# A change to a kernel

A Trainium2 kernel in Tile for eight cores. Each change is traced through the code before it is run; then its result is given, and at the end why.

## The inputs

From the reference program:

~~~python
kernel_name = 'mk_decoder_postln_d1_seqx_r4_c0ace6'
~~~

The reference program's inputs, by name, type and shape, before any split over the cores:

~~~text
x: bfloat16 [4, 512, 256]
ctx_512: bfloat16 [4, 1024, 128]
L0_attn_Wq: bfloat16 [256, 1024]
L0_attn_Wk: bfloat16 [256, 1024]
L0_attn_Wv: bfloat16 [256, 1024]
L0_attn_Wo: bfloat16 [1024, 256]
L0_attn_bo: bfloat16 [256]
L0_xattn_Wk: bfloat16 [256, 256]
L0_xattn_bk: bfloat16 [256]
L0_xattn_Wq: bfloat16 [256, 256]
L0_xattn_bq: bfloat16 [256]
L0_xattn_Wv: bfloat16 [256, 256]
L0_xattn_bv: bfloat16 [256]
L0_xattn_Wck: bfloat16 [128, 256]
L0_xattn_bck: bfloat16 [256]
L0_xattn_Wcq: bfloat16 [256, 256]
L0_xattn_bcq: bfloat16 [256]
L0_xattn_Wcv: bfloat16 [128, 256]
L0_xattn_bcv: bfloat16 [256]
L0_xattn_Wp: bfloat16 [256, 256]
L0_xattn_bp: bfloat16 [256]
L0_ffn_w1: bfloat16 [1024, 256]
L0_ffn_conv_w: bfloat16 [1024, 1, 3]
L0_ffn_conv_b: bfloat16 [1024]
L0_ffn_w2: bfloat16 [256, 1024]
~~~

## The kernel

This version passes the check below. Parts that the changes do not touch are left out, as marked.

~~~python
# ... lines 1 to 3 stand in the diff
import concourse.tile as tile
from concourse import mybir
from concourse.libnrt import (
    PhysicalAddress,
    get_dma_mask_from_physical,
    logical_to_physical_core_id,
)
BF = mybir.dt.bfloat16
F16 = mybir.dt.float16
F32 = mybir.dt.float32
ALU = mybir.AluOpType
ACTF = mybir.ActivationFunctionType
AX = mybir.AxisListType
PE, DVE, POOL, SP, ACT = (
    mybir.EngineType.PE,
    mybir.EngineType.DVE,
    mybir.EngineType.Pool,
    mybir.EngineType.SP,
    mybir.EngineType.Activation,
)
NARM = 512
MAGIC = 1536.0
def input_shard_spec():
    return {}
def _peer(arm, dst_rank):
    base = arm.logical - arm.logical % 8
    phys = logical_to_physical_core_id(base + dst_rank, arm.node_id_4)
# ... lines 31 to 36 stand in the diff
    e0[0, :] = 1.0
    hm = np.zeros((128, 8), np.float32)
    for h in range(8):
        hm[16 * h : 16 * h + 16, h] = 1.0
    masks = np.zeros((2, 128, 2, 64), np.float32)
    i = np.arange(64)[:, None]
    c = np.arange(64)[None, :]
    for p in range(2):
        masks[p, :64, 0] = i <= c
        masks[p, 64:, 0] = i <= c + p - 1
        masks[p, :64, 1] = i <= c - p
        masks[p, 64:, 1] = i <= c
    bf = ml_dtypes.bfloat16
    return np.concatenate([ident, e0, hm], 1).astype(bf), masks.reshape(2, 128, 128).astype(bf)
def kernel(tc, ins, outs):
    nc = tc.nc
    out = outs[0]
    G = [list(range(8))]
# ... lines 55 to 70 stand in the diff
        b_ac, p_ac = pid_ac // 2, pid_ac % 2
        def load_xk(a, s):
            eng, b_, p_ = ((nc.sync, b_sp, p_sp), (nc.scalar, b_ac, p_ac))[s]
            src = xv[bass.ds(b_, 1), bass.ds(p_ if s == 0 else 1 - p_, 1), a]
            eng.dma_start(out=xk[a][64 * s : 64 * s + 64], in_=src.squeeze(0).squeeze(0))
        cst = t_([128, 264], BF, "cst")
        nc.scalar.dma_start(out=cst[:], in_=ctab[:, :])
        def wload(eng, pid, name, key):
            w = t_([128, 2, 512], BF, name)
            eng.dma_start(
                out=w[:],
                in_=ins[key][:, :].rearrange("(k p) n -> p k n", p=128)[:, :, bass.ds((pid % 2) * 512, 512)],
# ... lines 83 to 92 left out
        nc.gpsimd.dma_start(
            out=msk[:].rearrange("p a b -> p (a b)"), in_=mtab[bass.ds(pid_pl % 2, 1)].squeeze(0)
        )
        wo = t_([128, 4, 256], BF, "wo")
        nc.sync.dma_start(
            out=wo[:],
            in_=ins["L0_attn_Wo"][:, :].rearrange("(c k p) n -> c p k n", c=2, p=128)[bass.ds(p_sp, 1)].squeeze(0),
        )
        ctx_sb = t_([128, 8, 128], BF, "ctx_sb")
        nc.sync.dma_start(
            out=ctx_sb[:],
            in_=ins["ctx_512"][:, :, :].rearrange("b (k p) d -> b p k d", p=128)[bass.ds(b_sp, 1)].squeeze(0),
        )
        xo = t_([128, 2, 256], BF, "xo")
        nc.gpsimd.dma_start(
            out=xo[:],
            in_=ins["x"][:, :, :]
            .rearrange("b (t i two) d -> b two i t d", two=2, i=128)[bass.ds(pid_pl // 2, 1), bass.ds(pid_pl % 2, 1)]
            .squeeze(0)
            .squeeze(0),
        )
        bob = t_([128, 256], BF, "bob")
        nc.gpsimd.dma_start(out=bob[:], in_=ins["L0_attn_bo"][:].partition_broadcast(128))
        bias = t_([128, 6, 2], BF, "bias")
        for i, nm in enumerate(["bcq", "bq", "bck", "bk", "bv", "bcv"]):
            nc.gpsimd.dma_start(out=bias[:, i, :], in_=ins[f"L0_xattn_{nm}"][:].rearrange("(g p) -> p g", p=128))
        bpb = t_([128, 256], BF, "bpb")
        nc.gpsimd.dma_start(out=bpb[:], in_=ins["L0_xattn_bp"][:].partition_broadcast(128))
        wck = t_([128, 256], BF, "wck")
        nc.sync.dma_start(out=wck[:], in_=ins["L0_xattn_Wck"][:, :])
        wcv = t_([128, 256], BF, "wcv")
        nc.sync.dma_start(out=wcv[:], in_=ins["L0_xattn_Wcv"][:, :])
        def wload2(eng, name, key):
            w = t_([128, 2, 256], BF, name)
            eng.dma_start(out=w[:], in_=ins[key][:, :].rearrange("(k p) n -> p k n", p=128))
            return w
        wcq = wload2(nc.sync, "wcq", "L0_xattn_Wcq")
        wq2 = wload2(nc.sync, "wq2", "L0_xattn_Wq")
        wk2 = wload2(nc.sync, "wk2", "L0_xattn_Wk")
        wv2 = wload2(nc.sync, "wv2", "L0_xattn_Wv")
        wp = wload2(nc.sync, "wp", "L0_xattn_Wp")
        w1b = t_([128, 256], BF, "w1b")
        nc.sync.dma_start(out=w1b[:], in_=ins["L0_ffn_w1"][bass.ds(pid_sp * 128, 128), :])
        w2b = t_([128, 2, 128], BF, "w2b")
        nc.sync.dma_start(
            out=w2b[:],
            in_=ins["L0_ffn_w2"][:, :].rearrange("(o p) h -> p o h", p=128)[:, :, bass.ds(pid_sp * 128, 128)],
        )
        cwb = t_([128, 3], BF, "cwb")
        nc.sync.dma_start(
            out=cwb[:], in_=ins["L0_ffn_conv_w"][:, :, :].rearrange("h a t -> h (a t)")[bass.ds(pid_sp * 128, 128), :]
        )
        rcv1 = [t_([128, 256], BF, f"rcv1_{t}") for t in range(2)]
        x1Tp = [t_([128, 2, 128], BF, f"x1Tp{t}") for t in range(2)]
        W = t_([128, 257, 2], BF, "W")
        wall = t_([128, 8, 1024], BF, "wall")
        wsr = t_([128, 8, 2], F32, "wsr")
# ... lines 150 to 155 stand in the diff
            nc.vector.memset(PD[i][:, :, 0:64], 0.0)
        V = [t_([128, 8, 65], BF, f"V{k}") for k in range(4)]
        for k in range(4):
            nc.vector.memset(V[k][:, :, 64:65], 1.0)
        for t in range(2):
            nc.vector.memset(Gt[t][:], 0.0)
        nc.vector.memset(W[:], 0.0)
        mhalf = t_([128, 2], F32, "mhalf")
        nc.gpsimd.memset(mhalf[:], -0.5)
        Vc = [t_([128, 2, 16, 17], BF, f"Vc{k}") for k in range(4)]
# ... lines 166 to 170 left out
        ones32 = t_([128, 128], F32, "ones32")
        nc.gpsimd.memset(ones32[:], 1.0)
        cbp = t_([128, 1024], BF, "cbp")
        nc.gpsimd.memset(cbp[:], 0.0)
        nc.gpsimd.dma_start(out=cbp[0:1, :], in_=ins["L0_ffn_conv_b"][None, :])
        ident = cst[:, 0:128]
        e0 = cst[:, 128:256]
        hm = cst[:, 256:264]
        hmB = t_([128, 8, 128], BF, "hmB")
        nc.gpsimd.tensor_copy(out=hmB[:], in_=hm.rearrange("p (h o) -> p h o", o=1).to_broadcast([128, 8, 128]))
        ident16 = t_([128, 128], F16, "ident16")
        nc.gpsimd.tensor_copy(out=ident16[:], in_=ident)
        cnt = {"F": 0, "D": 0}
        def nextP(kind):
            cnt[kind] += 1
            bufs = PF if kind == "F" else PD
            return bufs[cnt[kind] % len(bufs)]
# ... lines 188 to 195 stand in the diff
            s_rcv1 = cc.sems[0:2]
            s_x1 = cc.sems[2:4]
# ... lines 198 to 203 stand in the diff
                    pnc, rid, mask = _peer(arm, r ^ 1)
                    for o, i, sem in parts_fn(r):
                        cc.remote_dma(o, i, remote_sem=sem, pid=pnc, routing_id=rid, dma_engine_mask=mask)
            def psS(name="S"):
                return ps.tile([128, 2, 512], F32, name=name, tag="S")
            def psO(shape, name="O"):
                return ps.tile(shape, F32, name=name, tag="O", bufs=2)
            def psT(shape, dt, name="T"):
                return ps.tile(shape, dt, name=name, tag="T", bufs=2)
            def vcopy(o, i):
# ... lines 214 to 216 left out
            def warm(n):
                st = psT([128, 512], F32, "warm")
                for i in range(n):
                    nc.tensor.matmul(st[:], wz[:, 0:128], wz[:], start=True, stop=True)
            bgq = []
            def bg(n):
                for g in list(bgq):
# ... lines 224 to 230 left out
                    n -= 1 if cost is None else cost
# ... lines 232 to 238 left out
            def drain_until(key):
                while key not in done:
# ... lines 241 to 247 left out
            def step(score, kind, scale, pvs, n_bg, mask=None):
                st = psS()
                score(st)
                if kind == "F":
                    P = nextP("F")
                    nc.scalar.activation(
                        out=P[:].rearrange("p a b -> p (a b)"),
                        in_=st[:].rearrange("p a b -> p (a b)"),
                        func=ACTF.Exp,
                        scale=scale,
                    )
                else:
                    P = nextP("D")
                    nc.scalar.activation(
                        out=P[:, :, 64:128],
                        in_=st[:].rearrange("p a (h c) -> p (a h) c", h=8),
                        func=ACTF.Exp,
                        scale=scale,
# ... lines 266 to 271 left out
                if mask is not None:
                    def apply(P):
                        if kind == "F":
                            v = P[:, :, 0:64]
                            m = mask.rearrange("p (o c) -> p o c", o=1).to_broadcast([128, 8, 64])
                        else:
                            v = P[:, :, 64:128].rearrange("p (a s h) c -> p a s h c", a=2, s=2)
                            m = mask
                        if kind == "F":
                            nc.vector.tensor_tensor(out=v, in0=v, in1=m, op=ALU.mult)
                        else:
                            for a in range(2):
                                nc.vector.tensor_tensor(out=v[:, a], in0=v[:, a], in1=m, op=ALU.mult)
                    pend.append((now[0] + 1, apply, P))
                    lag += 1
                pend.extend([(now[0] + lag, f, P) for f in pvs])
                now[0] += 1
                return P
            def flush(upto=1 << 30):
                todo = [e for e in pend if e[0] <= upto]
                pend[:] = [e for e in pend if e[0] > upto]
                for _, f, P in sorted(todo, key=lambda e: e[0]):
                    f(P)
# ... lines 295 to 297 left out
            def make_xT(a):
                tp = psT([128, 2, 256], BF)
                for k in range(2):
                    for kt in range(2):
                        nc.tensor.transpose(
                            tp[:, kt, k * 128 : k * 128 + 128], xk[a][:, k, kt * 128 : kt * 128 + 128], ident
                        )
                vcopy(xT[a][:], tp[:])
            def proj_bank(a, w, dst, bank, ce, st):
                for j in range(2):
                    hp = 2 * bank + j
                    for kt in range(2):
                        nc.tensor.matmul(
                            st[:, j], w[:, kt, hp * 128 : hp * 128 + 128], xT[a][:, kt], start=kt == 0, stop=kt == 1
                        )
                ce(dst[:, 2 * bank : 2 * bank + 2], st[:])
            def qflat(a):
                return QT[a][:].rearrange("p h k s i -> p h (k s i)")
            def projv(kb, ce):
                a, k = kb // 2, kb % 2
                st = psT([128, 512], F32, "projv")
                for kt in range(2):
                    nc.tensor.matmul(
                        st[:], xT[a][:, kt, k * 128 : k * 128 + 128], wv[:, kt], start=kt == 0, stop=kt == 1
                    )
                ce(V[kb][:, :, 0:64], st[:].rearrange("p (h d) -> p h d", h=8))
            Rall = t_([128, 96], F32, "Rall")
            def mask4(m, n):
                return m.rearrange("p (s o) c -> p s o c", o=1).to_broadcast([128, n, 4, 64])
            def l1_score(s, kb, t):
                def score(st):
                    for hp in range(4):
                        for h in range(2):
                            nc.tensor.matmul(
                                st[:, h, hp * 128 : hp * 128 + 128],
                                KT[kb // 2][64 * h : 64 * h + 64, hp, (kb % 2) * 128 : (kb % 2) * 128 + 128],
                                QT[t][64 * h : 64 * h + 64, hp, :, s, :],
                                start=hp == 0,
                                stop=hp == 3,
                            )
                return score
            def l1_diag_score(t):
                def score(st):
                    for hp in range(4):
                        for h in range(2):
                            nc.tensor.matmul(
                                st[:, h].rearrange("p (s x c) -> p s x c", s=2, x=4)[:, :, hp, :],
# ... lines 345 to 351 left out
            def l1_pv(P, key, kb, s, first, last):
                if first:
                    Oc[key] = [psO([128, 4, 65]) for _ in range(2)]
                O = Oc[key]
# ... lines 356 to 364 left out
            def l1_norm(key):
                s, t = key
                O = Oc[key]
# ... lines 368 to 387 left out
            def ln_stats(z, name):
                st6 = work.tile([128, 6], F32, name=f"st{name}")
                mv = work.tile([128, 2], F32, name=f"mv{name}")
                rs = work.tile([128, 1], F32, name=f"rs{name}")
                nc.vector.bn_stats(out=st6[:], in_=z)
                nc.vector.bn_aggr(out=mv[:], in_=st6[:])
                nc.vector.tensor_scalar(out=mv[:, 1:2], in0=mv[:, 1:2], scalar1=1e-5, scalar2=None, op0=ALU.add)
                nc.gpsimd.tensor_tensor(out=rs[:], in0=mv[:, 1:2], in1=mhalf[:, 0:1], op=ALU.pow)
                return mv, rs
            def ln_apply(o, z, mv, rs):
                nc.vector.tensor_scalar(
                    out=o, in0=z, scalar1=mv[:, 0:1], scalar2=rs[:], op0=ALU.subtract, op1=ALU.mult
                )
            def transpose2(src):
                tp = psT([128, 2, 128], BF)
# ... lines 403 to 405 left out
            def g_qproj(wt, bi, t, qz):
                st = psT([128, 2, 128], F32, "q")
# ... lines 408 to 426 left out
            def g_l1(key, On):
                s, t = key
                yield from later(2)
                tp = psT([128, 4, 128], BF)
# ... lines 431 to 436 left out
                acc = psT([128, 256], F32, "acc")
                for hp in range(4):
                    nc.tensor.matmul(acc[:], OT[:, hp], wo[:, hp], start=hp == 0, stop=hp == 3)
                if s == 1:
# ... lines 441 to 443 left out
                    cc.wait_inc(s_rcv1[t], 16, acquire=[rcv1[t][:]])
# ... lines 445 to 447 left out
                mv, rs = ln_stats(zz[t][:], "1")
# ... lines 449 to 454 left out
                tp = transpose2(x1b)
                vcopy(x1To[t][:], tp[:])
                send(lambda r: [(x1Tp[t][:], x1To[t][:], s_x1[t])])
                cc.wait_inc(s_x1[t], 16, acquire=[x1Tp[t][:]])
# ... lines 459 to 469 left out
            def ctx_half(i, ce=vcopy):
                tp = psT([128, 512], BF)
# ... lines 472 to 474 left out
            def ctx_k(g, i, act=False):
                st = psT([128, 512], F32, "kc")
# ... lines 477 to 483 left out
            def ctx_v(k2, ce=vcopy):
                st = psT([128, 2, 256], F32, "vc")
                for i in range(2):
                    kb = 2 * k2 + i
# ... lines 488 to 509 left out
            bpv = t_([128, 256], F32, "bpv")
# ... lines 511 to 516 left out
            def g_bpv():
                st = psT([128, 256], F32, "bpv")
# ... lines 519 to 577 left out
            def l2_norm(O, t, base, first):
# ... lines 579 to 582 left out
                dst = yc if first else ys
# ... lines 584 to 586 left out
            def out_proj(src, lag):
                tp = transpose2(src[:].rearrange("p h d -> p (h d)"))
# ... lines 589 to 592 left out
                acc = psT([128, 256], F32, "accp")
# ... lines 594 to 596 left out
            def g_cross_out(t):
                yield from later(3)
                acc = yield from out_proj(yc[t], 1)
# ... lines 600 to 607 left out
            def l2_pv(P, key, vmat, h0, n, first, last):
                if first:
                    Oc[key] = psO([128, 16, 17])
                O = Oc[key]
# ... lines 612 to 629 left out
            def g_kv2(t):
# ... lines 631 to 640 left out
                for g in range(2):
                    st = psT([128, 256], F32, "k2")
# ... lines 643 to 650 left out
                for i in range(2):
                    st = psT([128, 256], F32, "v2")
# ... lines 653 to 683 left out
            wmean = t_([128, 2], F32, "wmean")
# ... lines 685 to 689 left out
            def g_wsum():
# ... lines 691 to 694 left out
                inc = cc.remote_dma_broadcast_einops(wsr[:], wsum[:], remote_sem=s_ws, repeat="R p f -> S p R f")
                cc.wait_inc(s_ws, inc, acquire=[wsr[:]])
                yield
            def g_ffn_weights():
                tot = psT([128, 16], F32, "tot")
# ... lines 700 to 720 left out
                for i in range(2):
                    nc.vector.scalar_tensor_tensor(
# ... lines 723 to 727 left out
                        op1=ALU.subtract,
                    )
                yield
                for j in range(3):
                    nc.vector.tensor_scalar(
                        out=wtap[:, j], in0=wqi[0][:], scalar1=cwb[:, j : j + 1], scalar2=None, op0=ALU.mult
                    )
                yield
                yield from later(2)
                tp = psT([128, 8, 128], BF)
                for kt in range(2):
                    for j in range(3):
                        nc.tensor.transpose(tp[:, kt * 3 + j], wtap[:, j, kt * 128 : kt * 128 + 128], ident)
                for dt_ in range(2):
                    nc.tensor.transpose(tp[:, 6 + dt_], wqi[1][:, dt_ * 128 : dt_ * 128 + 128], ident)
                vcopy(wmine[:], tp[:].rearrange("p a b -> p (a b)"))
                inc = cc.remote_dma_broadcast_einops(wall[:], wmine[:], remote_sem=s_wall, repeat="R p f -> S p R f")
                cc.wait_inc(s_wall, inc, acquire=[wall[:]])
# ... lines 746 to 748 left out
            def g_l2_out(t, lag):
                acc = yield from out_proj(ys[t], lag)
                z = work.tile([128, 256], F32, name="z2")
                nc.vector.tensor_tensor(out=z[:], in0=acc[:], in1=x1p[t][:], op=ALU.add)
                mv, rs = ln_stats(z[:], "2")
                zc = work.tile([128, 256], F32, name="zc")
                nc.vector.tensor_scalar(out=zc[:], in0=z[:], scalar1=mv[:, 0:1], scalar2=None, op0=ALU.subtract)
                am = work.tile([128, 5], F32, name="am")
                nc.gpsimd.tensor_scalar(
                    out=am[:, 1:2], in0=rs[:], scalar1=mv[:, 1:2], scalar2=1e-5, op0=ALU.mult, op1=ALU.mult
                )
                nc.vector.tensor_reduce(
                    out=am[:, 0:1], in_=zc[:], axis=AX.X, op=ALU.max, apply_absolute_value=True
                )
                yield
                yield from later(3 * lag)
                nc.vector.tensor_scalar(
                    out=am[:, 2:3], in0=am[:, 0:1], scalar1=am[:, 1:2], scalar2=1.0 / 127, op0=ALU.max, op1=ALU.mult
                )
                nc.vector.reciprocal(out=am[:, 3:4], in_=am[:, 2:3])
                nc.vector.tensor_scalar(
                    out=am[:, 4:5],
                    in0=am[:, 2:3],
                    scalar1=rs[:],
                    scalar2=wmean[:, 0:1],
                    op0=ALU.mult,
                    op1=ALU.mult,
                )
                xr = work.tile([128, 256], F16, name="xr")
                xq = work.tile([128, 256], BF, name="xq")
                nc.vector.tensor_scalar(
                    out=xr[:], in0=zc[:], scalar1=am[:, 3:4], scalar2=MAGIC, op0=ALU.mult, op1=ALU.add
                )
                nc.vector.tensor_scalar(
                    out=xq[:], in0=xr[:], scalar1=MAGIC, scalar2=am[:, 4:5], op0=ALU.subtract, op1=ALU.mult
                )
                yield
                yield from later(2 * lag)
                tp = transpose2(xq)
                vcopy(xqT[t][:], tp[:].rearrange("p k c -> p c k"))
                def wparts(r):
                    o = (1 if r % 2 else 0) + 128 * t
                    return [(W[:, o : o + 128, :], xqT[t][:], s_w[t])]
                send(wparts)
                cc.wait_inc(s_w[t], 16, acquire=[W[:]])
                yield
                nc.vector.tensor_scalar(out=x2[t][:], in0=zc[:], scalar1=rs[:], scalar2=None, op0=ALU.mult)
# ... lines 796 to 799 left out
            for kb in range(8):
                for g in range(2):
                    cross_step(0, kb, g, 2)
                    if (kb, g) == (3, 1):
                        bgq.append(g_qproj(wq2, 1, 0, qzs[0]))
# ... lines 805 to 811 left out
            for kb in range(8):
                for g in range(2):
                    cross_step(1, kb, g, 1)
                    if (kb, g) == (1, 0):
                        drain_until(("c", 0))
                        bgq.append(g_l2_out(0, 1))
                    if (kb, g) == (4, 0):
                        bgq.append(g_qproj(wq2, 1, 1, qzs[1]))
# ... lines 820 to 824 left out
            for kb in range(2):
                for g in range(2):
                    self_step(1, kb, g, 1, False, kb == 1 and g == 1)
# ... lines 828 to 830 left out
            def ffn_mm(t, hh, j):
                c0 = t * 128
                for kt in range(2):
                    lhs = (W[:, c0 : c0 + 128, kt], xqT[t][:, :, kt], W[:, c0 + 1 : c0 + 129, kt])[j]
                    rhs = wall[:, hh * 4 : hh * 4 + 4, (kt * 3 + j) * 128 : (kt * 3 + j) * 128 + 128]
                    nc.tensor.matmul(stf[t, hh], lhs, rhs, start=False, stop=(kt == 1 and j == 2))
            def ffn_bias(t, hh):
                nc.tensor.matmul(stf[t, hh], e0, cbp[:, hh * 512 : hh * 512 + 512], start=True, stop=False)
# ... lines 839 to 842 left out
            sb = [psS("ffn") for _ in range(2)]
# ... lines 844 to 848 left out
            for hh in range(2):
                stf[1, hh] = psO([128, 512], "ffn")[:]
                ffn_bias(1, hh)
            for _ in range(2):
                next(lo)
            for hh in range(2):
                ffn_mm(1, hh, 1)
            for hh in range(2):
                ffn_mm(0, hh, 2)
            for hh in range(2):
                ffn_mm(1, hh, 0)
# ... lines 860 to 865 stand in the diff
                hx[t] = t_([128, 4], F32, f"hx{t}")
                for hh in range(2):
                    th[t, hh] = t_([128, 512], F32, f"th{t}{hh}")
                    h2[t, hh] = t_([128, 512], F32, f"h2{t}{hh}")
                    hr[t, hh] = t_([128, 512], F16, f"hr{t}{hh}")
                    hq[t, hh] = t_([128, 4, 128], BF, f"hq{t}{hh}")
            def f_tanh(t, hh):
                nc.scalar.activation(out=th[t, hh][:], in_=stf[t, hh], func=ACTF.Tanh, scale=0.5)
            def f_h2(t, hh):
                nc.vector.scalar_tensor_tensor(
                    out=h2[t, hh][:], in0=th[t, hh][:], scalar=1.0, in1=stf[t, hh], op0=ALU.add, op1=ALU.mult
                )
            def f_max(t, hh):
                nc.vector.tensor_reduce(
                    out=hm2[t][:, hh : hh + 1], in_=h2[t, hh][:], axis=AX.X, op=ALU.max, apply_absolute_value=True
# ... lines 881 to 883 left out
            def f_scale2(t):
                nc.vector.tensor_scalar(
                    out=hx[t][:, 1:2], in0=hx[t][:, 0:1], scalar1=2e-5, scalar2=1.0 / 127, op0=ALU.max, op1=ALU.mult
                )
            def f_scale3(t):
                nc.vector.reciprocal(out=hx[t][:, 2:3], in_=hx[t][:, 1:2])
            def f_scale4(t):
                nc.vector.tensor_scalar(
                    out=hx[t][:, 3:4],
                    in0=hx[t][:, 1:2],
                    scalar1=wmean[:, 1:2],
                    scalar2=0.5,
                    op0=ALU.mult,
                    op1=ALU.mult,
                )
            def f_round(t, hh, act):
                if act:
                    nc.scalar.activation(
                        out=hr[t, hh][:], in_=h2[t, hh][:], func=ACTF.Identity, bias=magic[:], scale=hx[t][:, 2:3]
                    )
                else:
                    nc.vector.tensor_scalar(
                        out=hr[t, hh][:], in0=h2[t, hh][:], scalar1=hx[t][:, 2:3], scalar2=MAGIC, op0=ALU.mult, op1=ALU.add
                    )
            fo = [sb[t][:, 1, 0:256] for t in range(2)]
            def f_quant(t, hh, act):
                tp = psT([128, 4, 128], F16, "ht")
                for ho in range(4):
                    nc.tensor.transpose(tp[:, ho], hr[t, hh][:, ho * 128 : ho * 128 + 128], ident16[:])
                if act:
                    nc.scalar.activation(out=hq[t, hh][:], in_=tp[:], func=ACTF.Copy, bias=-MAGIC)
                else:
                    nc.vector.tensor_scalar(out=hq[t, hh][:], in0=tp[:], scalar1=-MAGIC, scalar2=None, op0=ALU.add)
            def f_w2(t, hh):
                for ho in range(4):
                    nc.tensor.matmul(
                        fo[t],
                        hq[t, hh][:, ho],
                        wall[:, hh * 4 + ho, 768:1024],
# ... lines 923 to 925 left out
            def ffn_out(t):
                z3 = work.tile([128, 256], F32, name="z3")
                nc.vector.scalar_tensor_tensor(
                    out=z3[:], in0=fo[t], scalar=hx[t][:, 3:4], in1=x2[t][:], op0=ALU.mult, op1=ALU.add
                )
                mv, rs = ln_stats(z3[:], "3")
                ob = Gt[t][:, 0, :]
                ln_apply(ob, z3[:], mv, rs)
                for arm in tc.SwitchCoreId([POOL], n=NARM):
                    r = arm.logical % 8
                    if r:
                        pnc, rid, mask = _peer(arm, 0)
                        cc.remote_dma(
# ... lines 939 to 950 stand in the diff
                nc.scalar.dma_start(out=ov[t, :, 2:4], in_=gv[:, 2:4])
            warm(7)
            for t in range(2):
                for hh in range(2):
                    f_tanh(t, hh)
            f_h2(0, 0)
            f_max(0, 0)
# ... lines 958 to 963 stand in the diff
            f_max(1, 0)
            f_scale3(0)
            f_round(0, 0, True)
            f_round(0, 1, True)
            f_h2(1, 1)
            f_scale4(0)
            f_max(1, 1)
            f_quant(0, 0, True)
            f_scale1(1)
            f_scale2(1)
            f_scale3(1)
            f_round(1, 0, False)
            f_round(1, 1, False)
            f_scale4(1)
            f_quant(0, 1, True)
            f_w2(0, 0)
            f_quant(1, 0, True)
            f_w2(0, 1)
# ... lines 982 to 986 stand in the diff
~~~

## The check

Each version is built for the chip and then run in the instruction-level simulator with its race detector on. The run must end, and the outputs must be finite and agree with the reference within bounds. A version can fail by a data race, a semaphore race, a deadlock, NaN or inf, wrong values, a read of memory that it has not written, or a refusal by the build. The simulator fills memory that was never written with NaN and refuses most reads of bytes that still belong to an earlier tile. Tile gives a tile its slot at its first write; tiles of one tag take their slots in the order in which the code first writes them, while other ready work may be reordered; a deadlock over slots is found when the kernel is built.

## Change 1, to the kernel above

~~~diff
--- before.py
+++ after.py
@@ -1,3 +1,4 @@
+from contextlib import ExitStack
 import ml_dtypes
 import numpy as np
 import concourse.bass as bass
@@ -31,6 +32,12 @@
     pa = PhysicalAddress.from_phys(phys, node_id=arm.node_id_4)
     mask = get_dma_mask_from_physical(arm.pa.phys, phys)
     return pa.pnc, pa.rid, mask
+def _total(arm):
+    total = 0
+    for q in range(1, 8):
+        ph = logical_to_physical_core_id(arm.logical + q, arm.node_id_4)
+        total += bin(get_dma_mask_from_physical(ph, arm.pa.phys)).count("1")
+    return total
 def _constants():
     ident = np.eye(128, dtype=np.float32)
     e0 = np.zeros((128, 128), np.float32)
@@ -55,16 +62,20 @@
     consts_np, masks_np = _constants()
     ctab = nc.inline_tensor(consts_np, name="ctab")
     mtab = nc.inline_tensor(masks_np, name="mtab")
+    ntab = nc.inline_tensor(np.triu(np.full((128, 128), -1e30, np.float32), 1), name="ntab")
     pid_sp = nc.sync.partition_id()
     pid_ac = nc.scalar.partition_id()
     pid_pl = nc.gpsimd.partition_id()
     with (
-        tc.sbuf_pool(name="big", bufs=1) as big,
+        tc.sbuf_pool(name="keep", bufs=1) as keep,
         tc.sbuf_pool(name="work", bufs=2) as work,
         tc.psum_pool(name="ps", bufs=2) as ps,
+        ExitStack() as scratch,
     ):
+        big = scratch.enter_context(tc.sbuf_pool(name="big", bufs=1))
+        kept = "wall wmean cbp cst ident16 bias bpv bob wck wcv wcq wq2 wk2 wv2 wp".split()
         def t_(shape, dt, name):
-            return big.tile(shape, dt, name=name)
+            return (keep if name in kept else big).tile(shape, dt, name=name)
         xk = [t_([128, 2, 256], BF, f"xk{a}") for a in range(2)]
         xv = ins["x"][:, :, :].rearrange("b (a kb i two) d -> b two a i kb d", two=2, i=64, a=2)
         b_sp, p_sp = pid_sp // 2, pid_sp % 2
@@ -150,6 +161,8 @@
         Gt = [t_([128, 8, 256], BF, f"G{t}") for t in range(2)]
         PF = [t_([128, 8, 128], BF, f"PF{i}") for i in range(4)]
         PD = [t_([128, 16, 128], BF, f"PD{i}") for i in range(2)]
+        flg = t_([128, 8], F32, "flg")
+        nc.vector.memset(flg[:], 96.0)
         wz = t_([128, 512], BF, "wz")
         nc.vector.memset(wz[:], 0.0)
         for i in range(2):
@@ -188,8 +201,8 @@
         with (
             tc.collective(
                 replica_groups=G,
-                shared_outs=[rcv1[0][:], rcv1[1][:], x1Tp[0][:], x1Tp[1][:], W[:], wall[:], wsr[:], Gt[0][:], Gt[1][:]],
-                sems=10,
+                shared_outs=[rcv1[0][:], rcv1[1][:], x1Tp[0][:], x1Tp[1][:], W[:], wall[:], wsr[:], Gt[0][:], Gt[1][:], flg[:]],
+                sems=11,
             ) as cc,
             tc.manual_schedule(),
         ):
@@ -198,6 +211,7 @@
             s_w = cc.sems[4:6]
             s_wall, s_ws = cc.sems[6:8]
             s_g = cc.sems[8:10]
+            s_flag = cc.sems[10]
             def send(parts_fn):
                 for arm in tc.SwitchCoreId([POOL], n=NARM):
                     r = arm.logical % 8
@@ -860,6 +874,36 @@
                 ffn_mm(1, hh, 2)
             magic = t_([128, 1], F32, "magic")
             nc.gpsimd.memset(magic[:], MAGIC)
+            def flag_send():
+                ok = t_([128, 96], F32, "ok")
+                ok2 = t_([128, 96], F32, "ok2")
+                nc.vector.tensor_scalar(out=ok[:], in0=Rall[:], scalar1=1e-30, scalar2=None, op0=ALU.is_ge)
+                nc.vector.scalar_tensor_tensor(
+                    out=ok2[:], in0=Rall[:], scalar=1e30, in1=ok[:], op0=ALU.is_le, op1=ALU.mult
+                )
+                cnt_ = t_([128, 1], F32, "cnt_")
+                nc.vector.tensor_reduce(out=cnt_[:], in_=ok2[:], axis=AX.X, op=ALU.add)
+                for arm in tc.SwitchCoreId([POOL], n=NARM):
+                    r = arm.logical % 8
+                    if r:
+                        pnc, rid, mask = _peer(arm, 0)
+                        cc.remote_dma(
+                            flg[:, r : r + 1], cnt_[:], remote_sem=s_flag, pid=pnc, routing_id=rid, dma_engine_mask=mask
+                        )
+                    else:
+                        cc.wait_inc(s_flag, _total(arm), acquire=[flg[:]])
+                return cnt_
+            def flag_sum(cnt_):
+                tot = psT([128, 9], F32, "ftot")
+                nc.tensor.matmul(tot[:, 0:8], ones32[:], flg[:], start=True, stop=False)
+                nc.tensor.matmul(tot[:, 8:9], ones32[:], cnt_[:], start=False, stop=True)
+                fmin = t_([128, 1], F32, "fmin")
+                nc.vector.tensor_reduce(out=fmin[:], in_=tot[:], axis=AX.X, op=ALU.min)
+                fint = t_([128, 1], mybir.dt.int32, "fint")
+                nc.vector.tensor_scalar(
+                    out=fint[:], in0=fmin[:], scalar1=128.0 * 96, scalar2=None, op0=ALU.is_lt
+                )
+                return fint
             th, h2, hx, hr, hq = {}, {}, {}, {}, {}
             hm2 = [t_([128, 2], F32, f"hm2{t}") for t in range(2)]
             for t in range(2):
@@ -939,12 +983,7 @@
                             Gt[t][:, r, :], ob, remote_sem=s_g[t], pid=pnc, routing_id=rid, dma_engine_mask=mask
                         )
                     else:
-                        base = arm.logical
-                        total = 0
-                        for q in range(1, 8):
-                            ph = logical_to_physical_core_id(base + q, arm.node_id_4)
-                            total += bin(get_dma_mask_from_physical(ph, arm.pa.phys)).count("1")
-                        cc.wait_inc(s_g[t], total, acquire=[Gt[t][:]])
+                        cc.wait_inc(s_g[t], _total(arm), acquire=[Gt[t][:]])
                 ov = out[:, :, :].rearrange("b (t i two) d -> t i b (two d)", two=2, i=128)
                 gv = Gt[t][:].rearrange("p (b two) d -> p b (two d)", two=2)
                 nc.sync.dma_start(out=ov[t, :, 0:2], in_=gv[:, 0:2])
@@ -958,6 +997,7 @@
             f_h2(0, 1)
             f_max(0, 1)
             run(lo)
+            cnt_ = flag_send()
             f_scale1(0)
             f_h2(1, 0)
             f_scale2(0)
@@ -982,5 +1022,286 @@
             f_quant(1, 1, False)
             f_w2(1, 0)
             f_w2(1, 1)
+            fint = flag_sum(cnt_)
             ffn_out(0)
+            unsafe = nc.values_load(fint[0:1, 0:1], min_val=0, max_val=1)
             ffn_out(1)
+        def fallback(fb, fw):
+            def load(name, key, k):
+                shape = [128, k, ins[key].shape[1]]
+                w = fb.tile(shape, BF, name=f"f_{name}")
+                nc.sync.dma_start(out=w[:], in_=ins[key][:, :].rearrange("(k p) n -> p k n", p=128))
+                return w
+            fwq, fwk, fwv = (load(n, f"L0_attn_W{n}", 2) for n in "qkv")
+            fwo = load("o", "L0_attn_Wo", 8)
+            negm = fb.tile([128, 128], F32, name="f_negm")
+            nc.sync.dma_start(out=negm[:], in_=ntab[:, :])
+            hmf = fb.tile([128, 8], F32, name="f_hmf")
+            nc.vector.tensor_copy(out=hmf[:], in_=hm)
+            def f_layernorm(o, z):
+                mv, rs = ln_stats(z, "f")
+                ln_apply(o, z, mv, rs)
+            def attend(scores, n, diag, scale, vals, d, o):
+                st = psS("f_s")
+                sf = st[:].rearrange("p a b -> p (a b)")
+                scores(st)
+                sm = fw.tile([128, 1024], F32, name="f_sm")
+                nc.vector.tensor_scalar(out=sm[:, 0:n], in0=sf[:, 0:n], scalar1=scale, scalar2=None, op0=ALU.mult)
+                if diag:
+                    nc.vector.tensor_tensor(out=sm[:, n - 128 : n], in0=sm[:, n - 128 : n], in1=negm[:], op=ALU.add)
+                stat = fw.tile([128, 4], F32, name="f_stat")
+                nc.vector.tensor_reduce(out=stat[:, 0:1], in_=sm[:, 0:n], axis=AX.X, op=ALU.max)
+                nc.vector.tensor_scalar(out=stat[:, 1:2], in0=stat[:, 0:1], scalar1=-1.0, scalar2=None, op0=ALU.mult)
+                P = fw.tile([128, 1024], BF, name="f_P")
+                nc.scalar.activation(
+                    out=P[:, 0:n], in_=sm[:, 0:n], func=ACTF.Exp, bias=stat[:, 1:2], accum_out=stat[:, 2:3]
+                )
+                nc.vector.reciprocal(out=stat[:, 3:4], in_=stat[:, 2:3])
+                nb = n // 128
+                PT = fw.tile([128, 8, 128], BF, name="f_PT")
+                for k0 in range(0, nb, 4):
+                    k1 = min(nb, k0 + 4)
+                    tp = psT([128, 4, 128], BF, "f_tp")
+                    for k in range(k0, k1):
+                        nc.tensor.transpose(tp[:, k - k0], P[:, k * 128 : k * 128 + 128], ident)
+                    nc.vector.tensor_copy(out=PT[:, k0:k1], in_=tp[:, 0 : k1 - k0])
+                O = psO([128, d], "f_O")
+                for k in range(nb):
+                    nc.tensor.matmul(O[:], PT[:, k], vals(k), start=k == 0, stop=k == nb - 1)
+                nc.vector.tensor_scalar(out=o, in0=O[:], scalar1=stat[:, 3:4], scalar2=None, op0=ALU.mult)
+            def proj_t(w, src, nk, g, n0, dst, bcol):
+                st = psT([128, 512], F32, "f_pr")
+                for kt in range(nk):
+                    nc.tensor.matmul(
+                        st[:], w[:, kt, g * 128 : g * 128 + 128], src[:, kt, n0 : n0 + 512], start=kt == 0, stop=kt == nk - 1
+                    )
+                if bcol is None:
+                    nc.vector.tensor_copy(out=dst, in_=st[:])
+                else:
+                    nc.vector.tensor_scalar(out=dst, in0=st[:], scalar1=bcol, scalar2=None, op0=ALU.add)
+            def transpose_rows(src, dst, nkt):
+                for t in range(4):
+                    for k0 in range(0, nkt, 4):
+                        k1 = min(nkt, k0 + 4)
+                        tp = psT([128, 4, 128], BF, "f_tr")
+                        for kt in range(k0, k1):
+                            nc.tensor.transpose(tp[:, kt - k0], src[:, t, kt * 128 : kt * 128 + 128], ident)
+                        nc.vector.tensor_copy(out=dst[:, k0:k1, t * 128 : t * 128 + 128], in_=tp[:, 0 : k1 - k0])
+            with tc.For_i(0, 4) as b:
+                xn = fb.tile([128, 4, 256], BF, name="f_xn")
+                nc.sync.dma_start(
+                    out=xn[:],
+                    in_=ins["x"][:, :, :].rearrange("b (t p) d -> b p t d", p=128)[bass.ds(b, 1)].squeeze(0),
+                )
+                cn = fb.tile([128, 8, 128], BF, name="f_cn")
+                nc.sync.dma_start(
+                    out=cn[:],
+                    in_=ins["ctx_512"][:, :, :].rearrange("b (k p) d -> b p k d", p=128)[bass.ds(b, 1)].squeeze(0),
+                )
+                xt = fb.tile([128, 2, 512], BF, name="f_xt")
+                transpose_rows(xn, xt, 2)
+                kt_ = fb.tile([128, 8, 512], BF, name="f_kt")
+                qt_ = fb.tile([128, 8, 512], BF, name="f_qt")
+                v_ = fb.tile([128, 4, 1024], BF, name="f_v")
+                for g in range(8):
+                    proj_t(fwk, xt, 2, g, 0, kt_[:, g], None)
+                    proj_t(fwq, xt, 2, g, 0, qt_[:, g], None)
+                for kb in range(4):
+                    for n in range(2):
+                        st = psT([128, 512], F32, "f_pv")
+                        for kt in range(2):
+                            nc.tensor.matmul(
+                                st[:],
+                                xt[:, kt, kb * 128 : kb * 128 + 128],
+                                fwv[:, kt, n * 512 : n * 512 + 512],
+                                start=kt == 0,
+                                stop=kt == 1,
+                            )
+                        nc.vector.tensor_copy(out=v_[:, kb, n * 512 : n * 512 + 512], in_=st[:])
+                on = fb.tile([128, 4, 1024], BF, name="f_on")
+                for h in range(16):
+                    hp, r0 = h // 2, 64 * (h % 2)
+                    for t in range(4):
+                        n = 128 * (t + 1)
+                        def scores(st):
+                            nc.tensor.matmul(
+                                st[:, 0, 0:n],
+                                qt_[r0 : r0 + 64, hp, t * 128 : t * 128 + 128],
+                                kt_[r0 : r0 + 64, hp, 0:n],
+                                start=True,
+                                stop=True,
+                            )
+                        attend(
+                            scores, n, True, 0.125, lambda k: v_[:, k, 64 * h : 64 * h + 64], 64, on[:, t, 64 * h : 64 * h + 64]
+                        )
+                ont = fb.tile([128, 8, 512], BF, name="f_ont")
+                transpose_rows(on, ont, 8)
+                xa = fb.tile([128, 4, 256], F32, name="f_xa")
+                xab = fb.tile([128, 4, 256], BF, name="f_xab")
+                def project(src, w, nk, t):
+                    acc = psT([128, 256], F32, "f_acc")
+                    for k in range(nk):
+                        nc.tensor.matmul(
+                            acc[:], src[:, k, t * 128 : t * 128 + 128], w[:, k], start=k == 0, stop=k == nk - 1
+                        )
+                    return acc
+                for t in range(4):
+                    acc = project(ont, fwo, 8, t)
+                    z = fw.tile([128, 256], F32, name="f_z")
+                    nc.vector.tensor_tensor(out=z[:], in0=acc[:], in1=xn[:, t], op=ALU.add)
+                    nc.vector.tensor_tensor(out=z[:], in0=z[:], in1=bob[:], op=ALU.add)
+                    f_layernorm(xa[:, t], z[:])
+                    nc.vector.tensor_copy(out=xab[:, t], in_=xa[:, t])
+                transpose_rows(xab, xt, 2)
+                q2 = fb.tile([128, 2, 512], BF, name="f_q2")
+                qc = fb.tile([128, 2, 512], BF, name="f_qc")
+                k2 = fb.tile([128, 2, 512], BF, name="f_k2")
+                kc = fb.tile([128, 2, 1024], BF, name="f_kc")
+                ct = fb.tile([128, 1, 1024], BF, name="f_ct")
+                for k0 in range(0, 8, 4):
+                    tp = psT([128, 4, 128], BF, "f_tc")
+                    for k in range(4):
+                        nc.tensor.transpose(tp[:, k], cn[:, k0 + k], ident)
+                    nc.vector.tensor_copy(
+                        out=ct[:, 0, k0 * 128 : k0 * 128 + 512], in_=tp[:].rearrange("p a b -> p (a b)")
+                    )
+                for g in range(2):
+                    proj_t(wq2, xt, 2, g, 0, q2[:, g], bias[:, 1, g : g + 1])
+                    proj_t(wcq, xt, 2, g, 0, qc[:, g], bias[:, 0, g : g + 1])
+                    proj_t(wk2, xt, 2, g, 0, k2[:, g], bias[:, 3, g : g + 1])
+                    for i in range(2):
+                        proj_t(
+                            wck[:].rearrange("p (k n) -> p k n", k=1),
+                            ct,
+                            1,
+                            g,
+                            i * 512,
+                            kc[:, g, i * 512 : i * 512 + 512],
+                            bias[:, 2, g : g + 1],
+                        )
+                v2 = fb.tile([128, 4, 256], BF, name="f_v2")
+                vc = fb.tile([128, 8, 256], BF, name="f_vc")
+                for kb in range(4):
+                    acc = project(xt, wv2, 2, kb)
+                    nc.vector.tensor_copy(out=v2[:, kb], in_=acc[:])
+                for kb in range(8):
+                    acc = psT([128, 256], F32, "f_vcp")
+                    nc.tensor.matmul(acc[:], ct[:, 0, kb * 128 : kb * 128 + 128], wcv[:], start=True, stop=True)
+                    nc.vector.tensor_copy(out=vc[:, kb], in_=acc[:])
+                yf = fb.tile([128, 4, 2, 256], BF, name="f_y")
+                for h in range(16):
+                    g = h // 8
+                    q2z = fw.tile([128, 512], BF, name="f_q2z")
+                    qcz = fw.tile([128, 512], BF, name="f_qcz")
+                    for dst, src in ((q2z, q2), (qcz, qc)):
+                        nc.vector.tensor_scalar(
+                            out=dst[:], in0=src[:, g], scalar1=hmf[:, h % 8 : h % 8 + 1], scalar2=None, op0=ALU.mult
+                        )
+                    for t in range(4):
+                        n = 128 * (t + 1)
+                        def scores(st):
+                            nc.tensor.matmul(
+                                st[:, 0, 0:n], q2z[:, t * 128 : t * 128 + 128], k2[:, g, 0:n], start=True, stop=True
+                            )
+                        def scores_c(st):
+                            for i in range(2):
+                                nc.tensor.matmul(
+                                    st[:, i],
+                                    qcz[:, t * 128 : t * 128 + 128],
+                                    kc[:, g, i * 512 : i * 512 + 512],
+                                    start=True,
+                                    stop=True,
+                                )
+                        hs = slice(16 * h, 16 * h + 16)
+                        attend(scores, n, True, 0.25, lambda k: v2[:, k, hs], 16, yf[:, t, 0, hs])
+                        attend(scores_c, 1024, False, 0.25, lambda k: vc[:, k, hs], 16, yf[:, t, 1, hs])
+                yt = fb.tile([128, 4, 512], BF, name="f_yt")
+                transpose_rows(yf[:].rearrange("p t s d -> p t (s d)"), yt, 4)
+                xqp = fb.tile([128, 2, 514], BF, name="f_xqp")
+                nc.vector.memset(xqp[:], 0.0)
+                xn2 = fb.tile([128, 4, 256], F32, name="f_xn2")
+                def quant(src, floor, n, name):
+                    am = fw.tile([128, 4], F32, name=f"f_am{name}")
+                    nc.vector.tensor_reduce(
+                        out=am[:, 0:1], in_=src, axis=AX.X, op=ALU.max, apply_absolute_value=True
+                    )
+                    nc.vector.tensor_scalar(
+                        out=am[:, 1:2], in0=am[:, 0:1], scalar1=floor, scalar2=1.0 / 127, op0=ALU.max, op1=ALU.mult
+                    )
+                    nc.vector.reciprocal(out=am[:, 2:3], in_=am[:, 1:2])
+                    r_ = fw.tile([128, n], F16, name=f"f_r{name}")
+                    nc.vector.tensor_scalar(
+                        out=r_[:], in0=src, scalar1=am[:, 2:3], scalar2=MAGIC, op0=ALU.mult, op1=ALU.add
+                    )
+                    return r_, am
+                for t in range(4):
+                    acc = psT([128, 256], F32, "f_accp")
+                    for k in range(4):
+                        nc.tensor.matmul(
+                            acc[:], yt[:, k, t * 128 : t * 128 + 128], wp[:, k % 2], start=k == 0, stop=k == 3
+                        )
+                    z = fw.tile([128, 256], F32, name="f_z")
+                    nc.vector.tensor_tensor(out=z[:], in0=acc[:], in1=xa[:, t], op=ALU.add)
+                    nc.vector.tensor_tensor(out=z[:], in0=z[:], in1=bpv[:], op=ALU.add)
+                    f_layernorm(xn2[:, t], z[:])
+                    xr, am = quant(xn2[:, t], 1e-5, 256, "x")
+                    nc.vector.tensor_tensor(out=am[:, 3:4], in0=am[:, 1:2], in1=wmean[:, 0:1], op=ALU.mult)
+                    xq = fw.tile([128, 256], BF, name="f_xq")
+                    nc.vector.tensor_scalar(
+                        out=xq[:], in0=xr[:], scalar1=MAGIC, scalar2=am[:, 3:4], op0=ALU.subtract, op1=ALU.mult
+                    )
+                    tp = psT([128, 2, 128], BF, "f_tq")
+                    for kt in range(2):
+                        nc.tensor.transpose(tp[:, kt], xq[:, kt * 128 : kt * 128 + 128], ident)
+                    nc.vector.tensor_copy(out=xqp[:, :, t * 128 + 1 : t * 128 + 129], in_=tp[:])
+                for t in range(4):
+                    st = psS("f_ffn")
+                    for hh in range(2):
+                        nc.tensor.matmul(st[:, hh], e0, cbp[:, hh * 512 : hh * 512 + 512], start=True, stop=False)
+                        for kt in range(2):
+                            for j in range(3):
+                                nc.tensor.matmul(
+                                    st[:, hh],
+                                    xqp[:, kt, t * 128 + j : t * 128 + j + 128],
+                                    wall[:, hh * 4 : hh * 4 + 4, (kt * 3 + j) * 128 : (kt * 3 + j) * 128 + 128],
+                                    start=False,
+                                    stop=kt == 1 and j == 2,
+                                )
+                    sf = st[:].rearrange("p a b -> p (a b)")
+                    th_ = fw.tile([128, 1024], F32, name="f_th")
+                    nc.scalar.activation(out=th_[:], in_=sf, func=ACTF.Tanh, scale=0.5)
+                    hh2 = fw.tile([128, 1024], F32, name="f_h2")
+                    nc.vector.scalar_tensor_tensor(
+                        out=hh2[:], in0=th_[:], scalar=1.0, in1=sf, op0=ALU.add, op1=ALU.mult
+                    )
+                    hr_, am = quant(hh2[:], 2e-5, 1024, "h")
+                    nc.vector.tensor_scalar(
+                        out=am[:, 3:4], in0=am[:, 1:2], scalar1=wmean[:, 1:2], scalar2=0.5, op0=ALU.mult, op1=ALU.mult
+                    )
+                    hq_ = fw.tile([128, 8, 128], BF, name="f_hq")
+                    for k0 in range(0, 8, 4):
+                        tp = psT([128, 4, 128], F16, "f_th16")
+                        for k in range(4):
+                            nc.tensor.transpose(tp[:, k], hr_[:, (k0 + k) * 128 : (k0 + k) * 128 + 128], ident16[:])
+                        nc.vector.tensor_scalar(
+                            out=hq_[:, k0 : k0 + 4], in0=tp[:], scalar1=-MAGIC, scalar2=None, op0=ALU.add
+                        )
+                    fo_ = psO([128, 256], "f_fo")
+                    for k in range(8):
+                        nc.tensor.matmul(fo_[:], hq_[:, k], wall[:, k, 768:1024], start=k == 0, stop=k == 7)
+                    z = fw.tile([128, 256], F32, name="f_z")
+                    nc.vector.scalar_tensor_tensor(
+                        out=z[:], in0=fo_[:], scalar=am[:, 3:4], in1=xn2[:, t], op0=ALU.mult, op1=ALU.add
+                    )
+                    ob_ = fw.tile([128, 256], BF, name="f_ob")
+                    f_layernorm(ob_[:], z[:])
+                    nc.sync.dma_start(
+                        out=out[:, :, :].rearrange("b (t p) d -> b t p d", p=128)[bass.ds(b, 1), t].squeeze(0), in_=ob_[:]
+                    )
+        scratch.close()
+        with (
+            tc.If(unsafe != 0),
+            tc.sbuf_pool(name="fb", bufs=1) as fb,
+            tc.sbuf_pool(name="fw", bufs=2) as fw,
+        ):
+            fallback(fb, fw)
~~~

### Trace

1. The diff, hunk by hunk.
 - The `ExitStack` import is added. `_total(arm)` is factored out of `ffn_out`.
 - `ntab` is a 128x128 fp32 inline constant.
 - One pool `big` becomes `keep`, plus a `big` held by `scratch`. `t_` chooses by name.
 - `flg` [128,8] F32 is set to 96.0 and added to `shared_outs`. `sems` goes from 10 to 11, with `s_flag = cc.sems[10]`.
 - `flag_send` and `flag_sum` are added: `ok`, `ok2`, `cnt_`, PSUM tag T tile `ftot`, `fmin`, `fint`.
 - The total inside `ffn_out` becomes `_total(arm)`.
 - Calls: `flag_send` after `run(lo)`; `flag_sum` before `ffn_out(0)`; `values_load` between the two `ffn_out` calls.
 - `fallback`, then `scratch.close()`, then `tc.If(unsafe != 0)` with pools `fb` and `fw`.

2. `_total`. The old loop used `base = arm.logical` and q = 1..7, and counted mask bits from each peer to arm's core. The new one has the same operands in the same order. It is called only in the arm where r is 0, so `arm.logical + q` stays in the group. The `s_g` waits are unchanged.

3. Do the flag increments match the wait? Ranks 1..7 each send one column `flg[:, r : r + 1]` to rank 0, with the mask from `_peer(arm, 0)`. Rank 0 waits for the sum of those masks' bits on `s_flag`, a semaphore with no other user. So no other increment can satisfy that wait.

4. Can the 96.0 memset race with an arriving column? `nc.vector.memset(flg[:], 96.0)` stands before the collective is entered, and `flg` is in `shared_outs` like `W` and `Gt`, which are also memset before entry and then written remotely. On rank 0, column 0 keeps 96 and columns 1..7 arrive before `acquire=[flg[:]]` completes. On other ranks all eight columns stay 96. Every byte read by `flag_sum` has a writer.

5. Is `Rall` complete when counted? It has 96 columns. Layer 1 has four (s,t) keys with eight heads, 32 columns; layer 2 has two tiles, two kinds and 16 heads, 64. That makes 96. The writes are in left-out lines; `flag_send` follows `run(lo)`, which exhausts the last generator. Nothing printed contradicts full coverage. `is_ge` and `is_le` give 1.0, and the reduction into fp32 gives 96 for normal denominators.

6. `flag_sum` in PSUM. `tot` is [128,9] F32, one bank of tag T. The first matmul, `start=True`, clears the bits of the bank and writes columns 0..7. The second, `start=False`, addresses column 8, whose bit is clear, so it overwrites rather than adds; the Trainium skill's PSUM page states exactly this for a matmul without `first_mm`. Each of the nine values is 128*96 = 12288, exact in fp32. The minimum is 12288, `is_lt` 12288 is false, and `fint` is 0. The slot queue is ordinary: T has two slots, and the earlier `ht` tiles are read by the `f_quant` copies already issued. Banks: S 2x2, O 2, T 2, which is 8.

7. So `unsafe` is 0 on ordinary inputs, within `min_val=0, max_val=1`. The fallback does not execute, but it is still built and scheduled in full.

8. Space in the second phase, per partition. `fb`: weights 12288 + 4096, masks about 544, five 8192-byte tiles (`kt_`, `qt_`, `v_`, `on`, `ont`), and the rest about 45 KB; near 103 KB. `fw`: about 25 KB times two bufs, near 50 KB. `keep`: `wall` 16384, `cbp` 2048, five 1024 weights and small ones, near 27 KB. With `work` the total is below the usable 208 KiB, provided `big`'s space is given back.

9. Which names does the fallback read that were created by `t_`? `ident`, `hm`, `e0` are views of `cst`: kept. `ident16`, `bias`, `bob`, `bpv`, `wck`, `wcv`, `wcq`, `wq2`, `wk2`, `wv2`, `wp`, `wall`, `wmean`, `cbp`: all in `kept`. `MAGIC` is an immediate there, so tile `magic` is not touched. PSUM comes from `ps`, still open.

10. What about helpers? `f_layernorm` calls `ln_stats(z, "f")`. That body holds `nc.gpsimd.tensor_tensor(out=rs[:], in0=mv[:, 1:2], in1=mhalf[:, 0:1], op=ALU.pow)`. `mhalf = t_([128, 2], F32, "mhalf")`, and "mhalf" is not in the `kept` string. It therefore lives in `big`.

11. `scratch.close()` runs before `fallback(fb, fw)` is traced. So the three layer norms per tile of the fallback read a tile of a closed pool. `st6`, `mv`, `rs` come from `work`, still open, so `mhalf` is the single stray operand.

12. What follows from it at build time? A tile's release depends on all its accessors, and the `pow` inside the If is one. The `fb` pool is opened after `big` is closed and needs the room it leaves: its first writes, the weight loads, wait for the release of `big`'s tiles. The If is scheduled as one unit, and its loads precede the `pow`. If the release waits for that `pow`, the loads wait for the release and the `pow` waits for the loads' results: a cycle, found at build. If the builder instead checks use after release, it reports a read of a released tile. Only if it binds the release to earlier accessors and checks nothing would the untaken branch hide the fault.

13. Remaining places. `scores` closures are called immediately in `attend`, so late binding of `h`, `t`, `n` is harmless. The `vals` lambdas likewise. K=64 matmuls start at partitions 0 and 64 for both operands. `v_`, `on`, `yf` are fully written before reading. The two VectorE operands in one instruction never both come from PSUM: `hh2` takes `th_` from SBUF and `sf` from PSUM. The DMAs touching `out` are ordered as DRAM dependencies.

14. Weighing. The flag path is sound, and the space fits. The one fault is `mhalf`, read by the fallback after its pool has been closed. It is met while the program is built, on every input, most likely as a cycle between the release of `big` and the `fb` tiles. A read of released data is the next candidate, and a pass through the untaken branch remains possible.

Verdict before the run: it deadlocks (chance of passing: 25 in 100).

### Result

The version deadlocked.

~~~text
concourse.bass_interp.DeadlockException: Deadlock detected!
Core 0, ins I-6286, BassTilePoolBoundary (release boundary of pool big) from kernel.py::1301 deadlocked waiting for instruction I-11875, InstTensorTensor from kernel.py::409 to complete in instruction I-6286
Core 0, ins I-6286, BassTilePoolBoundary (release boundary of pool big) from kernel.py::1301 deadlocked waiting for instruction I-11656, InstTensorTensor from kernel.py::409 to complete in instruction I-6286
Core 0, ins I-6286, BassTilePoolBounda
~~~

## Trying a fix

Steps 10 to 12 found it: line 409 is the `pow` of `ln_stats`, which reads `mhalf`; I-11875 and I-11656 are two fallback copies. I-6286, the boundary of `big` at line 1301, waits for both. The message is cut after that. `mhalf` must outlive `big`, so it belongs in `kept`.

~~~diff
--- before.py
+++ after.py
@@ -74,5 +74,5 @@
     ):
         big = scratch.enter_context(tc.sbuf_pool(name="big", bufs=1))
-        kept = "wall wmean cbp cst ident16 bias bpv bob wck wcv wcq wq2 wk2 wv2 wp".split()
+        kept = "wall wmean cbp cst ident16 bias bpv bob wck wcv wcq wq2 wk2 wv2 wp mhalf".split()
         def t_(shape, dt, name):
             return (keep if name in kept else big).tile(shape, dt, name=name)
~~~

With `mhalf` in `keep`, every printed tile that `fallback` reads comes from `keep`, `work`, `ps`, `fb` or `fw`, so the boundary of `big` waits for no instruction inside the If. The move costs 8 bytes a partition before padding, small against the spare space. A fault hidden by the deadlock may remain in the conditional block, its loop or its space, but nothing printed points to one. Chance of passing: 85 in 100.

The patched version deadlocked.

~~~text
concourse.bass_interp.DeadlockException: Deadlock detected!
Tile f_v_6341 (needed by I-6409, InstTensorCopy from kernel.py::1120) is waiting for a slot of tag 'f_v' (without tag= or offset=, a tile's tag is its name) of pool 'fb' (bufs=1); all of that tag's slots are held by f_v_6298.
Tile f_pv_6414 (needed by I-6415, InstMatmult from kernel.py::1113) is waiting for a slot of tag 'T' of pool 'ps' (bufs=2); all of that tag's slots are held by f_pv_6406, f_pv_6410.
Tile f_s_6561 (needed by I-6562, InstMatmult from kernel.py::1127) is waiting for a slot of tag 'S' of pool 'ps' (bufs=2); all of that tag's slots are held by f_s_6523, f_s_6541.
Tile f_stat_6482 (needed by I-6483, InstTensorReduce from kernel.py::1053) is waiting for a slot of tag 'f_stat' (without tag= or offset=, a tile's tag is its name) of pool 'fw' (bufs=2); all of that tag's slots are held by f_stat_6444, f_stat_6462.
[cut]
~~~

### A second try, on top of the first

The boundary of `big` is gone from the printed part of the message; another fault that it hid now shows. Two tiles of `fb` share the name `f_v`. `load("v", ...)` names the weights `f"f_{name}"`, so `fwv` is f_v_6298, and the loop's `v_` is f_v_6341, needed by the copy at line 1120. With `bufs=1` the second waits for the release of the first, whose later matmuls at 1113 need T slots. Those are held by f_pv_6406 and f_pv_6410, whose copies write `v_`: a cycle. The S and `f_stat` waits come behind it; the rest is cut. The line `v_ = fb.tile(...)` set it off. A repair can supply a second name; renaming `v_` touches one line. No other printed name in `fb` or `fw` joins more tiles that must live together than the pool has `bufs`.

~~~diff
--- before.py
+++ after.py
@@ -1103,5 +1103,5 @@
                 kt_ = fb.tile([128, 8, 512], BF, name="f_kt")
                 qt_ = fb.tile([128, 8, 512], BF, name="f_qt")
-                v_ = fb.tile([128, 4, 1024], BF, name="f_v")
+                v_ = fb.tile([128, 4, 1024], BF, name="f_vals")
                 for g in range(8):
                     proj_t(fwk, xt, 2, g, 0, kt_[:, g], None)
~~~

The weights and the values now hold separate slots, so the first copy into `v_` can run, the `f_pv` tiles are released and attention proceeds. `fb` grows by 4096 bytes, to about 105 KB; with `fw` near 50 KB and `keep` near 27 KB, about 25 KB remain for `work` and padding, which looks enough. The risk is a space refusal or a third fault in the loop or the If. Chance of passing: 82 in 100.

The patched version passed the check.

The run confirms that the two edits together build and pass; the patched version was not run on a chip. The patch cures the fault and gives up only 4096 bytes a partition in `fb`, no part of the change. By step 7 the branch is not taken, so the fallback's values stay untested. The first forecast's "nothing printed points to one" is false: `load("v", ...)` and `v_` both gave `f_v`. The second forecast's "about 105 KB" is false as well: step 8's 103 KB already counts `fwv` and `v_` apart, so `fb` grows from about 99 KB to about 103 KB, and more than the stated 25 KB remains.

## Why change 1 failed

Two rules decide the case. A tile's release depends on all its accessors (the Tile rules), wherever they stand in the code, so a pool's boundary cannot precede a later reader. In the kernel before the change `big` was one pool, open to the end, which protected the `pow` of `ln_stats`.

A tile's tag is its name unless a tag or offset is given, so equal names share the `bufs` slots of a pool (the second run's message says what the tag is). With `bufs=1`, a second tile can be written only after the last use of the first. `fwv` is still read by the value matmuls after the first write of `v_`, so one slot cannot serve both. No such pair existed before the change, which brought in `fb` and both tiles.

On a chip. The build stops while the instructions are being ordered, so no program exists and nothing reaches a chip.

On a chip. The build stops while the instructions are being ordered, so no program exists and nothing reaches a chip.

The trace in hindsight. Steps 10 to 12 decided the first deadlock and hold. The first message settles step 12's open alternatives: the release counts the accessors inside the If.

Step 14 is false in "The one fault is `mhalf`": `fwv` and `v_` also shared the name `f_v` in a pool of one buffer, a second slot deadlock that steps 8 and 13 passed over and the second run showed. The patched version does not have it. Step 11's "single stray operand" holds for pool `big`. Step 8's 103 KB for `fb` is about 4 KB too high for the version as it stood, since the shared name gave `fwv` and `v_` one slot of 8192 bytes; it fits the patched version.

Step 5's 96 columns rested on left-out lines.

To carry over. When a pool is split and part of it closed early, list every tile that later code reads or writes, including operands inside shared helpers such as `ln_stats`, and check each is in the pool that stays open. In the new single-buffer pool, also check that no two live tiles share a tag, which without `tag=` or `offset=` is the name, including names built by a helper from an f-string.
